# A change to a kernel

A Trainium2 kernel in raw Bass. Each change is traced through the code before it is run; then its result is given, and at the end why.

## The inputs

The reference program's inputs, by name, type and shape:

~~~text
x: float32 [4096, 128]
adj: float32 [4096, 4096]
L0_gnn_context: float32 [4096, 256]
L0_gnn_W_common: float32 [128, 256]
L0_gnn_w_left: float32 [128]
L0_gnn_b_left: float32 []
L0_gnn_w_right: float32 [128]
L0_gnn_b_right: float32 []
L0_ffn_Wr: float32 [128, 8]
L0_ffn_br: float32 [8]
L0_ffn_ln_g: float32 [8, 128]
L0_ffn_ln_b: float32 [8, 128]
L0_ffn_W1: float32 [8, 128, 512]
L0_ffn_b1: float32 [8, 512]
L0_ffn_W2: float32 [8, 512, 128]
L0_ffn_b2: float32 [8, 128]
~~~

## The kernel

This version passes the check below. Parts that the changes do not touch are left out, as marked.

~~~python
import concourse.bass as bass
from concourse import mybir
from contextlib import ExitStack
FP32 = mybir.dt.float32
FP32R = mybir.dt.float32r
U32 = mybir.dt.uint32
ALU = mybir.AluOpType
BF16 = mybir.dt.bfloat16
I32 = mybir.dt.int32
U8 = mybir.dt.uint8
ACT = mybir.ActivationFunctionType
AX_X = mybir.AxisListType.X
P = 128
N = 4096
D = 128
T = N // P
KC = 256 // P
IT = 4
G = T // IT
GI = IT * P
JC = 512
C = N // JC
# ... lines 23 to 25 left out
E = 8
H = 512
HB = H // P
DA = D + 1
SLOPE = 0.2
EPS = 1e-5
CT = 4
PAIRS = 4
XT = 8
# ... lines 35 to 39 left out
PW = D + 2
TR = 2 * P
REGION = N + TR
NT = 2 * N // TR + E - 1
EARLY = 16
OPENED = 32
LATE = 2 * E
UNROLL = 8
LAST = (NT - 1) // UNROLL
XS = 4
PADS = E * REGION
SPARE = NT - 2 * N // TR
class Count:
    def __init__(self, engine, sem):
        self.engine, self.sem, self.base, self.n = engine, sem, 0, 0
# ... lines 55 to 58 left out
    def mark(self, instruction):
        instruction.then_inc(self.sem, 1)
        self.n += 1
    def wait(self, but=0):
        self.engine.wait_ge(self.sem, self.base + self.n - but)
# ... lines 64 to 69 left out
def build(nc, x, adj, context, W_common, w_left, b_left, w_right, b_right,
          Wr, br, ln_g, ln_b, W1, b1, W2, b2, out):
    ctx = ExitStack()
    with ctx:
        def sb(name, shape, dt=FP32):
            return ctx.enter_context(nc.sbuf_tensor(name, shape, dt))
        def sem(name):
            return ctx.enter_context(nc.semaphore(name))
# ... lines 78 to 80 left out
        xt = sb("x_rows", [P, T, D])
# ... lines 82 to 88 left out
        ln_rows = sb("ln_and_b1_rows", [2 * E + E * HB, P])
        ln_cols = sb("ln_and_b1_columns", [P, 2 * E + E * HB])
        gcol, bcol, b1c = ln_cols[:, 0:E], ln_cols[:, E:2 * E], ln_cols[:, 2 * E:2 * E + E * HB]
        b2_row = sb("b2_row", [P, E * D])
# ... lines 93 to 98 stand in the diff
        wc_sb = sb("w_common", [P, KC * P])
        wlr = sb("w_left_right", [P, 2])
# ... lines 101 to 117 left out
        pm = sb("post_mean_scratch", [P, 2, 8, IT])
        y1 = sb("y1", [P, IT, D])
# ... lines 120 to 132 left out
        rden = sb("rden", [P, IT])
# ... lines 134 to 137 left out
        pay = sb("payload", [P, IT, 2, PW])
        padt = sb("padding", [P, 2 * E, PW])
        rows_of = sb("rows_per_expert", [P, E])
        full = sb("full_tiles", [P, 3, E])
        bounds = sb("tile_bounds", [P, 3 * E])
        starts = sb("tile_starts", [P, 3 * E])
        counts = sb("late_counts", [P, 2, LATE])
        past = sb("tiles_past", [P, LATE])
        upto = sb("up_to", [P, LATE, LATE])
# ... lines 147 to 160 left out
        w1e = sb("w1_of_tile", [P, 2, 2, H], FP32R)
        hT = sb("hidden_T", [P, 2, HB, TR])
        xs = sb("tile_rows", [P, XS, 2, PW])
        yb = sb("y_biased", [P, 2, 2, D])
        xT_hi = sb("tile_T_high", [P, 2, TR], FP32R)
        xT_lo = sb("tile_T_low", [P, 2, TR], FP32R)
        sb("rest_of_ring", [P, RING * IT * JC - 2 * 2 * H - 2 * HB * TR - XS * 2 * PW - 2 * 2 * TR - 2 * 2 * D])
        QT = T // 4
# ... lines 169 to 173 left out
        ps = ctx.enter_context(nc.psum_tensor("psum", [P, 8, 512], FP32))
        SUMS, TURN, Y_T, BETA = 0, 2, 6, 7
        MAXES = TURN + 1
        psH, psX, psY = 0, 4, (5, 7)
        ld_small, ld_x, ld_w1, ld_w2 = sem("ld_small"), [sem(f"ld_x{k}") for k in range(T // XT)], sem("ld_w1"), sem("ld_w2")
        ld_ctx = [sem(f"ld_ctx{k}") for k in range(T // CT)]
        ld_bias, ld_biases, ld_ln_rows = sem("ld_bias"), sem("ld_left_right_bias"), sem("ld_ln_rows")
        ln_cols_ps, ln_cols_ok, lefts = sem("ln_cols_ps"), sem("ln_cols_ok"), sem("lefts_done")
        adj_ld = [sem(f"adj_loaded{k}") for k in range(RING)]
        consts, rows_sb = sem("consts_ready"), sem("folded_rows_sb")
        dve_own, act_own, pool_own, pool_held = sem("dve_own"), sem("act_own"), sem("pool_own"), sem("pool_held")
        folded, folded_sb = sem("folded"), sem("folded_sb")
        ctxT_ps, ctxT_sb, ctxT_used = sem("ctxT_ps"), sem("ctxT_sb"), sem("ctxT_used")
        rowmax, maxes_ps, allmax, v_ready, beta_in, beta_ok = (
            sem(n) for n in ("rowmax", "row_maxima_everywhere", "allmax", "v_ready", "beta_in", "beta_row_ok"))
        brow_ps = sem("brow_ps")
        var_ready, rstd_ready = sem("var_ready"), sem("rstd_ready")
        tested_first, tested, turned, masked, p_free = (
            sem(n) for n in ("first_adj_tested", "adj_tested", "adj_turned", "masked", "p_free"))
        sums_free, first_sums = sem("sums_free"), sem("first_sums_done")
        y_ready, yT_ps, yT_sb, lg_ps, lg_in, lg_exp = (sem(n) for n in ("y_ready", "yT_ps", "yT_sb", "lg_ps", "lg_in", "lg_exp"))
        rden_ok, relu_ok, x_new, stats_ok, norm_ok = (sem(n) for n in ("rden_ok", "relu_ok", "x_new", "stats_ok", "norm_ok"))
        xn_ready, pay_ready, either_ok, rank_ps, slot_ok, scattered = (sem(n) for n in ("xn_ready", "pay_ready", "either_ok", "rank_ps", "slot_ok", "scattered"))
        lnb_ps, bias_ready, table_ok, pads_out = sem("lnb_ps"), sem("bias_ready"), sem("table_ok"), sem("pads_out")
# ... lines 198 to 204 stand in the diff
        h_ps, h_gelu, spares_set, spares_out = sem("h_ps"), sem("h_gelu"), sem("spares_set"), sem("spares_out")
        y_ps, y_added, y_gated, row_info = sem("y_ps"), sem("y_added"), sem("y_gated"), sem("row_info")
        sent = [sem(f"result_sent{k}") for k in range(UNROLL)]
        PIECES = ((0, 0, QT), (1, 0, QT), (2, 0, QT), (3, 0, QT // 2), (3, QT // 2, QT))
        res_ld, summed, stored = [sem(f"results_loaded{k}") for k in range(len(PIECES))], sem("summed"), sem("stored")
# ... lines 210 to 213 left out
        def wait_tested(engine, n):
            if n < EARLY_TESTS:
                engine.wait_ge(tested_first, n + 1)
            else:
                engine.wait_ge(tested, n - EARLY_TESTS + 1)
        def by_group(rows):
            return rows.rearrange("p (g i) d -> p g (i d)", i=IT)
        def steps(engine, body, before):
            for k in range(EARLY):
                for serve in before.get(k, ()):
                    serve()
                body(k // UNROLL, k % UNROLL)
            for serve in before.get(EARLY, ()):
                serve()
            with engine.Fori(EARLY // UNROLL, LAST) as h:
                for q in range(UNROLL):
                    body(h, q)
            for q in range(NT - UNROLL * LAST):
                for serve in before.get(UNROLL * LAST + q, ()):
                    serve()
                body(LAST, q)
# ... lines 235 to 240 left out
        def _(sp):
            def load(n):
                sp.dma_start(ring[:, n % RING], adj_v[n // C, n % C]).then_inc(adj_ld[n % RING], 16)
            def context_in(k):
                at = slice(CT * k, CT * (k + 1))
                sp.dma_start(by_group(ctx_sb[:, at]), context_v[:, k * CT // IT:(k + 1) * CT // IT]).then_inc(ld_ctx[k], 16)
            def x_in(k):
                at = slice(XT * k, XT * (k + 1))
# ... lines 249 to 259 left out
            for n in range(RING, G * C):
# ... lines 261 to 267 left out
                if n == 3 * C:
                    sp.wait_ge(ctxT_ps, PAIRS)
                    sp.wait_ge(lefts, 1)
                    sp.dma_start(w1.rearrange("p (e h) -> p e h", e=E), W1.rearrange("e d h -> d e h")).then_inc(ld_w1, 16)
                if n == 5 * C:
                    sp.wait_ge(lefts, 3)
                    sp.dma_start(w2.rearrange("p (e k d) -> p e k d", e=E, k=HB), W2.rearrange("e (k p) d -> p e k d", p=P)).then_inc(ld_w2, 16)
                wait_tested(sp, n - RING)
                load(n)
            def pads(e0, e1):
                sp.wait_ge(pads_known, 1)
                for e in range(e0, e1):
                    at = sp.value_load(pad_at[0:1, e:e + 1], min_val=e * REGION, max_val=e * REGION + N)
                    sp.dma_start(routed_rows[bass.ds(at, TR)].rearrange("(a p) w -> p a w", p=P), padt[:, 2 * e:2 * e + 2]).then_inc(pads_out, 16)
            def all_rows_out():
                sp.wait_ge(pads_out, 16 * E)
                sp.wait_ge(table_ok, 2)
                sp.wait_ge(scattered, 16 * 2 * T)
            wait_tested(sp, G * C - 1)
            sp.wait_ge(early_out, 1)
            sp.wait_ge(table_ok, 1)
            def rows_in(h, q):
                if not (isinstance(h, int) and UNROLL * h + q < XS):
# ... lines 291 to 297 stand in the diff
                for o in range(2):
                    sp.dma_start(res[k][:, o, t0:t1],
                                 results[o * N:(o + 1) * N].rearrange("(p t) d -> p t d", p=P)[:, QT * k + t0:QT * k + t1]).then_inc(res_ld[n], 16)
            def piece_out(n):
                k, t0, t1 = PIECES[n]
                sp.wait_ge(summed, n + 1)
                sp.dma_start(out_v[:, (QT * k + t0) // IT:(QT * k + t1) // IT], by_group(res[k][:, 0, t0:t1])).then_inc(stored, 16)
            for q in range(UNROLL):
                sp.wait_ge(sent[q], 32 * (OPENED // UNROLL))
# ... lines 307 to 309 left out
            for q in range(UNROLL):
                sp.wait_ge(sent[q], 32 * ((NT - q + UNROLL - 1) // UNROLL))
# ... lines 312 to 315 left out
            sp.wait_ge(stored, 16 * len(PIECES))
        @block.gpsimd
        def _(pool):
# ... lines 319 to 358 left out
            def x_moments(k):
                pool.wait_ge(x_stats, k + 1)
                at = slice(XT * k, XT * (k + 1))
# ... lines 362 to 372 left out
            def post_moments(g, k):
                pool.wait_ge(stats_ok, 2 * g + (k + 1))
                moments([post_stats[:, k, :, n] for n in range(6)], [pm[:, k, n] for n in range(8)], IT, norm_ok, 4 * g + 2 * k)
# ... lines 376 to 409 left out
            def low_w1(e):
                at = slice(e * H, (e + 1) * H)
                pool.wait_ge(w1_high, e + 1)
                nc.gpsimd.tensor_tensor(w1[:, at], w1[:, at], w1_hi[:, at], ALU.subtract).then_inc(w1_split, 1)
            def last_power(k):
                pool.wait_ge(last_var, k + 1)
                nc.gpsimd.tensor_tensor(pm[:, k, 6], pm[:, k, 3], half[:, 0:IT], ALU.pow).then_inc(norm_ok, 2)
            x_moments(2)
            x_moments(3)
            pool.dma_start(wr_sb[:], Wr).then_inc(ld_bias, 16)
            pool.dma_start(ln_rows[0:E], ln_g).then_inc(ld_ln_rows, 16)
            pool.dma_start(ln_rows[E:2 * E], ln_b).then_inc(ld_ln_rows, 16)
            pool.dma_start(ln_rows[2 * E:2 * E + E * HB], b1.rearrange("e (j p) -> (e j) p", p=P)).then_inc(ld_ln_rows, 16)
            pool.dma_start(br_row[:], br.rearrange("(a e) -> a e", a=1).broadcast_to([P, E])).then_inc(ld_bias, 16)
            pool.dma_start(b2_row[:], b2.rearrange("(a e) d -> a (e d)", a=1).broadcast_to([P, E * D])).then_inc(ld_bias, 16)
            for g in range(G - 1):
                post(g)
            scatter(G - 2, 0)
            scatter(G - 2, 1)
# ... lines 429 to 435 stand in the diff
            def last_rows():
                destinations(G - 1, G - 1 + ROWS_AT)
                scatter(G - 1, 0)
                scatter(G - 1, 1)
            def last_rows_too():
                scatter(G - 1, 2)
                scatter(G - 1, 3)
            def send(h, q):
                pool.wait_ge(y_gated, UNROLL * h + (q + 1))
                carry_wait(UNROLL * h + (q + G - (1 if isinstance(h, int) and UNROLL * h + q < ROWS_AT else 0)))
# ... lines 446 to 452 stand in the diff
            def test(n):
                act.wait_ge(adj_ld[n % RING], 16 * (n // RING + 1))
                if n >= RING:
                    act.wait_ge(turned, n - RING + 1)
                for k in range(2):
                    at = slice(k * IT // 2, (k + 1) * IT // 2)
# ... lines 459 to 466 left out
            nc.scalar.activation(wrows[:, 1], ps[:, 4, 0:KC * P], ACT.Copy).then_inc(rows_sb, 1)
            for n in range(PAIRS):
# ... lines 469 to 471 left out
                nc.scalar.activation(ctxT[:, n % 2], ps[:, 5 + n % 2], ACT.Copy).then_inc(ctxT_sb, 1)
            act.wait_ge(folded, 3)
            nc.scalar.activation(wrows[:, 0], ps[:, 2, 0:KC * P], ACT.Copy).then_inc(rows_sb, 1)
            act.wait_ge(allmax, 1)
            nc.scalar.activation(xh[:, :, D], lr[:, 1], ACT.Exp, bias=rmax[:, 3:4], scale=SLOPE).then_inc(v_ready, 1)
            nc.scalar.activation(wv[:], lr[:, 1], ACT.Exp, bias=rmax[:, 2:3], scale=1.0 - SLOPE).then_inc(v_ready, 1)
            def beta_exp(g):
# ... lines 479 to 481 left out
                nc.scalar.activation(beta_row[:, g % 2], ps[:, BETA], ACT.Exp, scale=SLOPE - 1.0).then_inc(beta_ok, 1)
            def save_sums(g):
                for k, (s, n) in enumerate(((first_sums, g + 1), (p_free, (g + 1) * NB))):
                    act.wait_ge(s, n)
                    nc.scalar.activation(gsum[:, 2 * k:2 * k + 2].rearrange("p b d -> p (b d)"),
                                         ps[:, SUMS + k, 0:2 * DA], ACT.Copy).then_inc(sums_free, 1)
            def post_relu(g):
                act.wait_ge(rden_ok, g + 1)
# ... lines 490 to 500 stand in the diff
                last.then_inc(y_ready, 1)
# ... lines 502 to 512 stand in the diff
                own(last)
                nc.scalar.activation(pay[:, :, 1, 0:D], pay[:, :, 0, 0:D], ACT.Copy).then_inc(xn_ready, 1)
            def post_exp(g):
                act.wait_ge(lg_in, g + 1)
                nc.scalar.activation(lg[:], lgs[:], ACT.Exp).then_inc(lg_exp, 1)
            def normal_x(k):
                act.wait_ge(x_norm_ok, 2 * k)
                for t in range(XT * k, XT * (k + 1)):
                    nc.scalar.activation(xh[:, t, 0:D], xt[:, t], ACT.Identity, scale=ms[:, 6, t:t + 1], bias=ms[:, 7, t:t + 1]).then_inc(xh_ok, 1)
            def scale_w1(e):
                act.wait_ge(lnb_ps, e + 1)
                at = slice(e * H, (e + 1) * H)
                nc.scalar.activation(w1[:, at], w1[:, at], ACT.Copy, scale=gcol[:, e:e + 1]).then_inc(w1_scaled, 1)
            def high_w1(e):
                act.wait_ge(w1_scaled, e + 1)
# ... lines 528 to 533 stand in the diff
            def first_group():
                for n in (1, 2):
                    test(n)
# ... lines 537 to 544 left out
                for n in range(7, C + TEST_AHEAD):
                    test(n)
            def group(g):
                for c in range(C):
                    if g * C + c + TEST_AHEAD < G * C:
# ... lines 550 to 555 stand in the diff
                        beta_exp(g + 1)
                    if c >= 6 and 0 <= 2 * (g - W1_GROUP) + c - 6 < E:
                        scale_w1(2 * (g - W1_GROUP) + c - 6)
                        high_w1(2 * (g - W1_GROUP) + c - 6)
            beta_exp(0)
# ... lines 561 to 567 stand in the diff
                act.wait_ge(x_turned, UNROLL * h + (q + 1))
                nc.scalar.activation(xT_hi[:, q % 2], ps[:, psX, 0:TR], ACT.Copy).then_inc(xT_sb, 1)
            def gelu(h, q):
                e = act.value_load(table[0:1, 0, bass.ds(UNROLL * h + q, 1)], min_val=0, max_val=E - 1)
                if not (isinstance(h, int) and UNROLL * h + q < 2):
# ... lines 573 to 579 stand in the diff
                act.wait_ge(y_added, UNROLL * h + (q + 1))
                for a in range(2):
                    last = nc.scalar.activation(yo[:, q, a], yb[:, q % 2, a], ACT.Copy, scale=gq[:, q, a:a + 1])
                last.then_inc(y_gated, 1)
# ... lines 584 to 590 stand in the diff
                if exists(h, q + 2):
# ... lines 592 to 601 stand in the diff
        @block.vector
        def _(dve):
            own = Count(dve, dve_own)
            def centre(a, n):
# ... lines 606 to 613 left out
                nc.vector.tensor_scalar(m[4], m[0], 1.0 / D, EPS, ALU.mult, ALU.add).then_inc(var_ready, 1)
            dve.wait_ge(folded, 2)
            nc.vector.tensor_copy(wck[:].rearrange("p k o -> p (k o)"), ps[:, 1, 0:2 * KC]).then_inc(folded_sb, 1)
# ... lines 617 to 630 left out
            def test(n):
                dve.wait_ge(adj_ld[n % RING], 16 * (n // RING + 1))
                for k in range(2):
                    at = slice(k * IT // 2, (k + 1) * IT // 2)
# ... lines 635 to 640 left out
            def left_of(t):
# ... lines 642 to 644 left out
                if t % XT == XT - 1:
                    at = slice(t + 1 - XT, t + 1)
# ... lines 647 to 674 left out
            def post_sums(g):
                dve.wait_ge(sums_free, 2 * g + 2)
                nc.vector.reciprocal(rden[:], gsum[:, :, D]).then_inc(rden_ok, 1)
# ... lines 678 to 687 left out
            def post_logits(g):
                dve.wait_ge(lg_ps, g + 1)
                own.mark(nc.vector.tensor_tensor(lg[:], ps[:, Y_T, 0:IT * E].rearrange("p (i e) -> p i e", i=IT),
                                                 br_row[:].unsqueeze(1).broadcast_to([P, IT, E]), ALU.add))
# ... lines 692 to 706 left out
            def post_chosen(g):
                dve.wait_ge(norm_ok, 4 * g + 3)
                own.wait()
# ... lines 710 to 712 left out
                nc.vector.tensor_tensor(either[:], chosen[:, :, 0], chosen[:, :, 1], ALU.add).then_inc(either_ok, 1)
                own.mark(nc.vector.tensor_tensor(pay[:, :, :, D + 1], top[:, :, 0:2],
                                                 rtop[:].unsqueeze(2).broadcast_to([P, IT, 2]), ALU.mult))
            def post_slots(g):
# ... lines 717 to 720 left out
                own.mark(nc.vector.tensor_tensor(picked[:], chosen[:], place[:].unsqueeze(2).broadcast_to([P, IT, 2, E]), ALU.mult))
            def post_slots_out(g):
                own.wait()
                own(nc.vector.tensor_reduce(slotf[:], picked[:], AX_X, ALU.add))
                nc.vector.tensor_copy(slot[:], slotf[:]).then_inc(slot_ok, 1)
            def fold_b1(e):
# ... lines 727 to 736 stand in the diff
                v = [post_stats[:, k, :, n] for n in range(6)]
                m = [pm[:, k, n] for n in range(8)]
                own.mark(nc.vector.tensor_tensor(m[0], v[1], v[4], ALU.add))
                own.mark(nc.vector.tensor_tensor(m[1], v[1], v[4], ALU.subtract))
                own(nc.vector.tensor_tensor(m[2], v[2], v[5], ALU.add))
                own.mark(nc.vector.tensor_scalar(m[5], m[0], -0.5, None, ALU.mult))
                own(nc.vector.tensor_tensor(m[3], m[1], m[1], ALU.mult))
                own(nc.vector.scalar_tensor_tensor(m[4], m[3], D / 4.0, m[2], ALU.mult, ALU.add))
                nc.vector.tensor_scalar(m[3], m[4], 1.0 / D, EPS, ALU.mult, ALU.add).then_inc(last_var, 1)
# ... lines 746 to 752 stand in the diff
            def count_tiles(over):
                own.wait()
                own.mark(nc.vector.tensor_scalar(tiles_i[:, 0], rows_of[:], float(over), None, ALU.add))
            def shift_tiles():
                own.wait()
                own.mark(nc.vector.tensor_scalar(tiles_i[:, 1], tiles_i[:, 0], TR.bit_length() - 1, None, ALU.logical_shift_right))
            def tiles_to(to):
                own.wait()
                own.mark(nc.vector.tensor_copy(to, tiles_i[:, 1]))
            def up_to(each, n):
                own.wait()
                own.mark(nc.vector.tensor_tensor(sums_upto[:, 0:n, 0:n], each.unsqueeze(1).broadcast_to([P, n, n]), upto[:, 0:n, 0:n], ALU.mult))
            def sum_up_to(to, n):
                own.wait()
                own.mark(nc.vector.tensor_reduce(to, sums_upto[:, 0:n, 0:n], AX_X, ALU.add))
            def skip_of_early():
                own.wait()
                own.mark(nc.vector.tensor_scalar(full[:, 2], full[:, 0], -float(TR), float(REGION), ALU.mult, ALU.add))
            def early_left():
                own.wait()
                own.mark(nc.vector.tensor_tensor(taken[:, 0], full[:, 0], full[:, 1], ALU.subtract))
            def early_left_too():
                own.wait()
                own.mark(nc.vector.tensor_scalar(taken[:, 1], taken[:, 0], float(EARLY), None, ALU.add))
            def take_early():
# ... lines 778 to 781 left out
            def compare_tiles(ends, m, n):
                own.wait()
                own.mark(nc.vector.tensor_tensor(cmp_of(0, m, n), kk[:, 0:n].unsqueeze(1).broadcast_to([P, m, n]),
                                                 ends.unsqueeze(2).broadcast_to([P, m, n]), ALU.is_ge))
            def compare_skips(skips, m, n):
                own.wait()
                own.mark(nc.vector.tensor_tensor(cmp_of(1, m, n), cmp_of(0, m, n), skips.unsqueeze(2).broadcast_to([P, m, n]), ALU.mult))
            def sum_compared(m, n):
                own.wait()
                for k in range(2):
                    own.mark(nc.vector.tensor_reduce(tab[:, k, 0:n], cmp_of(k, m, n).rearrange("p e n -> p n e"), AX_X, ALU.add))
            def fill_table(k0, n, expert):
                own.wait()
                own.mark(nc.vector.scalar_tensor_tensor(tab[:, 2, 0:n], kk[:, 0:n], float(TR), tab[:, 1, 0:n], ALU.mult, ALU.add))
                own.mark(nc.vector.tensor_scalar(table[:, 0, k0:k0 + n], tab[:, expert, 0:n], float(E - 1), None, ALU.min))
            def fill_early():
# ... lines 798 to 808 stand in the diff
                        22: post_logits, 23: post_logits_max, 25: post_top, 26: post_which, 27: post_chosen,
                        30: post_slots, 31: post_slots_out}
            LN_STATS = {0: 8, 1: 12, 6: 16, 7: 20, 12: 24, 13: 28}
            def turned_mask(b):
                return ps[:, TURN + b // JB % RING].bitcast(U8).rearrange("p (i k) -> p k i", k=JB)[:, b % JB]
            LEFT_AT = (1, 5, 7, 9, 14, 16, 17, 21)
            def group(g):
                for b in range(NB):
                    B = g * NB + b
                    if g == 0:
                        if b < XT:
                            normal(b)
                        if b in LN_STATS:
                            stats_of(LN_STATS[b])
                    elif b in services:
                        services[b](g - 1)
                    if g < 3 and (b >= 16 if g == 0 else b in LEFT_AT):
                        if g == 0 and b % 2 == 0:
                            left_of(XT + (b - 16) // 2)
                        if g:
                            left_of(XT * (g + 1) + LEFT_AT.index(b))
                    if g == G - 1 and b in early_table:
                        early_table[b]()
                    if b == 28 and 0 <= g - W1_GROUP < E // 2:
                        fold_b1(2 * (g - W1_GROUP))
                    if b % JB == 0:
                        dve.wait_ge(turned, B // JB + 1)
                    if b == 0:
                        dve.wait_ge(beta_ok, g + 1)
                    if B >= DEEP:
# ... lines 839 to 851 stand in the diff
                count_rows()
                count_tiles(TR - 1)
                shift_tiles()
                tiles_to(bounds[:, 2 * E:3 * E])
            def late_counts():
                own.wait()
# ... lines 858 to 865 left out
            def compare_last():
                compare_tiles(past[:], LATE, NT - EARLY)
                compare_skips(counts[:, 1], LATE, NT - EARLY)
            def sum_last():
# ... lines 870 to 873 left out
            def fill_last():
# ... lines 875 to 878 left out
            def fetch_w1(h, q):
                e = dve.value_load(table[0:1, 0, bass.ds(UNROLL * h + q, 1)], min_val=0, max_val=E - 1)
                if not (isinstance(h, int) and UNROLL * h + q < 2):
                    dve.wait_ge(h_ps, UNROLL * h + (q - 1))
                nc.vector.tensor_copy(w1e[:, q % 2, 0], w1_hi[:, bass.ds(e * H, H)])
                nc.vector.tensor_copy(w1e[:, q % 2, 1], w1[:, bass.ds(e * H, H)]).then_inc(w1_there, 1)
            def low_part(h, q):
                dve.wait_ge(xT_sb, UNROLL * h + (q + 1))
                nc.vector.tensor_tensor(xT_lo[:, q % 2], ps[:, psX, 0:TR], xT_hi[:, q % 2].bitcast(FP32), ALU.subtract).then_inc(x_low, 1)
            def info(h, q):
                if not (isinstance(h, int) and h == 0):
                    dve.wait_ge(sent[q], 32 * h)
                dve.wait_ge(xs_ld[q % XS], 16 * (UNROLL // XS) * h + 16 * (q // XS + 1))
                nc.vector.tensor_copy(dq[:, q], xs[:, q % XS, :, D])
                nc.vector.tensor_copy(gq[:, q], xs[:, q % XS, :, D + 1]).then_inc(row_info, 1)
            def out_y(h, q):
                e = dve.value_load(table[0:1, 0, bass.ds(UNROLL * h + q, 1)], min_val=0, max_val=E - 1)
                dve.wait_ge(y_ps, UNROLL * h + (q + 1))
                if not (isinstance(h, int) and UNROLL * h + q < 2):
# ... lines 898 to 912 stand in the diff
                    out_y(*shifted(h, q, -1))
                if exists(h, q + 2):
                    fetch_w1(*shifted(h, q, 2))
# ... lines 916 to 926 stand in the diff
                own.mark(nc.vector.tensor_tensor(res[k][:, 0, t0:t1], res[k][:, 0, t0:t1], res[k][:, 1, t0:t1], ALU.add))
            def add_rows(n):
                k, t0, t1 = PIECES[n]
# ... lines 930 to 939 stand in the diff
        def _(pe):
            pe.wait_ge(ld_small, 3 * 16)
            def folded_row(o):
                nc.tensor.matmul(ps[:, 2 + 2 * o, 0:KC * P], wlr[:, o:o + 1].broadcast_to([P, P]), wc_sb[:],
# ... lines 944 to 950 left out
            pe.wait_ge(consts, 2)
# ... lines 952 to 995 left out
            def add_up(g, b):
# ... lines 997 to 1002 left out
                for i in range(IT):
                    if b == 0 and i % 2 == 0 and g:
                        pe.wait_ge(sums_free, 2 * (g - 1) + (i // 2 + 1))
                    at = ps[:, SUMS + i // 2, (i % 2) * DA:(i % 2 + 1) * DA]
# ... lines 1007 to 1011 left out
            def post_T(g):
                pe.wait_ge(y_ready, g + 1)
                for i in range(IT):
                    last = nc.tensor.transpose(ps[:, Y_T, i * P:(i + 1) * P], y1[:, i], ident[:])
                last.then_inc(yT_ps, 1)
            def post_logits(g):
                pe.wait_ge(yT_sb, g + 1)
                for i in range(IT):
                    last = nc.tensor.matmul(ps[:, Y_T, i * E:(i + 1) * E], yT[:, i * P:(i + 1) * P], wr_sb[:], start=True, stop=True)
                last.then_inc(lg_ps, 1)
            def post_ranks(g):
                pe.wait_ge(either_ok, g + 1)
                at = ps[:, Y_T, 64:64 + (IT + 1) * E]
                nc.tensor.matmul(at[:, 0:IT * E], before[:], either[:].rearrange("p i e -> p (i e)"), start=True, stop=False,
                                 skip_group_check=True)
                for k in range(1, IT + 1):
                    last = nc.tensor.matmul(at[:, k * E:(IT + 1) * E], onesb[:], either[:, 0:IT + 1 - k].rearrange("p i e -> p (i e)"),
                                            start=False, stop=(k == IT), skip_group_check=True)
                last.then_inc(rank_ps, 1)
            def fold(e):
                if e == 0:
                    pe.wait_ge(ld_w1, 16)
                for j in range(HB):
# ... lines 1035 to 1040 stand in the diff
                        turn((g * NB + b + AHEAD) // JB)
                    add_up(g, b)
                    if g:
                        if b == 16:
                            post_T(g - 1)
                        if b == 18:
                            post_logits(g - 1)
                        if b == 27:
                            post_ranks(g - 1)
                    if g == 2 and b == 2:
                        pe.wait_ge(beta_ok, g + 1)
                        pe.wait_ge(ld_ln_rows, 3 * 16)
                        rows = 2 * E + E * HB
                        nc.tensor.transpose(ps[:, BETA, 0:rows], ln_rows[:], ident[0:rows, 0:rows]).then_inc(ln_cols_ps, 1)
                    if b == 10 and g < G - 1:
                        beta_rows(g + 1)
                    if b in (21, 22) and 0 <= g - W1_GROUP < E // 2:
# ... lines 1058 to 1063 stand in the diff
            pe.wait_ge(rows_sb, 2)
# ... lines 1065 to 1088 stand in the diff
                if not (isinstance(h, int) and UNROLL * h + q < 2):
                    pe.wait_ge(y_added, UNROLL * h + (q - 1))
                for a in range(2):
                    for j in range(HB):
                        last = nc.tensor.matmul(ps[:, psY[q % 2], a * D:(a + 1) * D], hT[:, q % 2, j, a * P:(a + 1) * P],
                                                w2[:, bass.ds(e * H + j * D, D)], start=(j == 0), stop=(j == HB - 1))
# ... lines 1095 to 1102 stand in the diff
                if exists(h, q + 2):
                    rows_T(*shifted(h, q, 2))
# ... lines 1105 to 1111 stand in the diff
        'L0_gnn_b_right', 'L0_ffn_Wr', 'L0_ffn_br', 'L0_ffn_ln_g', 'L0_ffn_ln_b', 'L0_ffn_W1', 'L0_ffn_b1',
        'L0_ffn_W2', 'L0_ffn_b2']
# ... lines 1114 to 1129 left out
~~~

## The check

Each version is built for the chip and then run in the instruction-level simulator with its race detector on. The run must end, and the outputs must be finite and agree with the reference within bounds. A version can fail by a data race, a semaphore race, a deadlock, NaN or inf, wrong values, a read of memory that it has not written, or a refusal by the build. The simulator fills memory that was never written with NaN and refuses most reads of bytes that still belong to an earlier tile.

## Change 1, to the kernel above

~~~diff
--- before.py
+++ after.py
@@ -93,6 +93,7 @@
         pbuf = sb("p_buf", [P, DEEP, GI])
         gsum = sb("graph_sums", [P, IT, DA])
         ident = sb("ident", [P, P])
+        warm = sb("warm", [P, 1])
         ones = sb("ones", [P, P])
         onesb = sb("ones_bf16", [P, P], BF16)
         before = sb("before", [P, P], BF16)
@@ -198,7 +199,7 @@
         xs_ld = [sem(f"rows_loaded{k}") for k in range(XS)]
         x_turned, xT_sb = sem("x_turned"), sem("xT_sb")
         w1_high, w1_split, x_low = sem("w1_high"), sem("w1_split"), sem("x_low")
-        w1_there, last_var, last_bias = sem("w1_there"), sem("last_var"), sem("last_bias")
+        w1_there, last_var = sem("w1_there"), sem("last_var")
         w1_scaled, pads_known = sem("w1_scaled"), sem("pads_known")
         early_out = sem("early_rows_out")
         x_stats, x_norm_ok, xh_first, xh_ok = sem("x_stats"), sem("x_norm_ok"), sem("xh_first"), sem("xh_ok")
@@ -291,7 +292,7 @@
                     sp.wait_ge(row_info, UNROLL * h + (q + 1 - XS))
                 at = sp.value_load(table[0:1, 1, bass.ds(UNROLL * h + q, 1)], min_val=0, max_val=PADS + (SPARE - 1) * TR)
                 sp.dma_start(xs[:, q % XS], routed_rows[bass.ds(at, TR)].rearrange("(a p) w -> p a w", p=P)).then_inc(xs_ld[q % XS], 16)
-            steps(sp, rows_in, {12: (lambda: pads(0, 3),), 13: (lambda: pads(3, 6),), 14: (lambda: pads(6, E),),
+            steps(sp, rows_in, {13: (lambda: pads(0, 3),), 14: (lambda: pads(3, 6),), 15: (lambda: pads(6, E),),
                                 EARLY: (all_rows_out,)})
             def piece_in(n):
                 k, t0, t1 = PIECES[n]
@@ -429,7 +430,7 @@
             last_power(0)
             scatter(G - 2, 2)
             scatter(G - 2, 3)
-            ROWS_AT = 5
+            ROWS_AT = 10
             def second_power():
                 pool.wait_ge(scattered, 16 * 2 * IT * (G - 1))
                 last_power(1)
@@ -446,7 +447,7 @@
                 for a in range(2):
                     pool.indirect_dma_start(out=results, out_offset=bass.IndirectOffsetOnAxis(ap=dq[:, q, a:a + 1], axis=0),
                                             in_=yo[:, q, a], in_offset=None).then_inc(sent[q], 16)
-            steps(pool, send, {2: (second_power,), ROWS_AT: (last_rows,), ROWS_AT + 1: (last_rows_too,)})
+            steps(pool, send, {1: (second_power,), ROWS_AT: (last_rows,), ROWS_AT + 1: (last_rows_too,)})
         @block.scalar
         def _(act):
             own = Count(act, act_own)
@@ -490,11 +491,8 @@
                 for i in range(IT):
                     last = nc.scalar.activation(y1[:, i], gsum[:, i, 0:D], ACT.Relu, scale=rden[:, i:i + 1])
                 last.then_inc(relu_ok, 1)
-            def post_norm(g, last=False):
-                if last:
-                    act.wait_ge(last_bias, 1)
-                else:
-                    act.wait_ge(norm_ok, 4 * g + 2)
+            def post_norm(g):
+                act.wait_ge(norm_ok, 4 * g + 2)
                 for i in range(IT):
                     last = nc.scalar.activation(y1[:, i], xt[:, bass.ds(IT * g + i, 1)].rearrange("p a d -> p (a d)"), ACT.Identity,
                                                 scale=pm[:, 0, 6, i:i + 1], bias=pm[:, 0, 7, i:i + 1])
@@ -502,11 +500,8 @@
             def post_T(g):
                 act.wait_ge(yT_ps, g + 1)
                 nc.scalar.activation(yT[:], ps[:, Y_T], ACT.Copy).then_inc(yT_sb, 1)
-            def post_tokens(g, last=False):
-                if last:
-                    act.wait_ge(last_bias, 2)
-                else:
-                    act.wait_ge(norm_ok, 4 * g + 4)
+            def post_tokens(g):
+                act.wait_ge(norm_ok, 4 * g + 4)
                 for i in range(IT):
                     last = nc.scalar.activation(pay[:, i, 0, 0:D], y1[:, i], ACT.Identity,
                                                 scale=pm[:, 1, 6, i:i + 1], bias=pm[:, 1, 7, i:i + 1])
@@ -528,6 +523,8 @@
                 at = slice(e * H, (e + 1) * H)
                 nc.scalar.activation(w1_hi[:, at].bitcast(FP32R), w1[:, at], ACT.Copy).then_inc(w1_high, 1)
             services = {0: (save_sums,), 1: (post_relu,), 3: (post_norm,), 4: (post_T,), 5: (post_exp,), 6: (post_tokens,)}
+            def gelu_table():
+                nc.scalar.activation(warm[:], ident[:, 0:1], ACT.Gelu)
             def ln_columns():
                 act.wait_ge(ln_cols_ps, 1)
                 nc.scalar.activation(ln_cols[:], ps[:, BETA, 0:2 * E + E * HB], ACT.Copy).then_inc(ln_cols_ok, 1)
@@ -550,6 +547,8 @@
                         test(g * C + c + TEST_AHEAD)
                     for serve in services.get(c, ()):
                         serve(g - 1)
+                    if g == G - 1 and c == 6:
+                        gelu_table()
                     if g == 2 and c == 1:
                         ln_columns()
                     if c == 3 and g < G - 1:
@@ -561,7 +560,6 @@
             first_group()
             for g in range(1, G):
                 group(g)
-            save_sums(G - 1)
             def turn_out(h, q):
                 if not (isinstance(h, int) and UNROLL * h + q < 2):
                     act.wait_ge(h_ps, UNROLL * h + (q - 1))
@@ -573,7 +571,7 @@
                     act.wait_ge(y_ps, UNROLL * h + (q - 1))
                 act.wait_ge(h_ps, UNROLL * h + (q + 1))
                 for j in range(HB):
-                    last = nc.scalar.activation(hT[:, q % 2, j], ps[:, psH + 2 * (q % 2) + j // 2, (j % 2) * TR:(j % 2 + 1) * TR],
+                    last = nc.scalar.activation(hT[:, q % 2, j], ps[:, psH + 2 * ((q + 1) % 2) + j // 2, (j % 2) * TR:(j % 2 + 1) * TR],
                                                 ACT.Gelu, bias=b1c[:, bass.ds(e * HB + j, 1)])
                 last.then_inc(h_gelu, 1)
             def gate(h, q):
@@ -584,7 +582,7 @@
             act.wait_ge(bias_ready, E // 2)
             act.wait_ge(table_ok, 1)
             turn_out(0, 0)
-            post_relu(G - 1)
+            save_sums(G - 1)
             turn_out(0, 1)
             def step(h, q):
                 gelu(h, q)
@@ -592,10 +590,8 @@
                     turn_out(*shifted(h, q, 2))
                 if exists(h, q - 1):
                     gate(*shifted(h, q, -1))
-            between = {2: (lambda: post_norm(G - 1, last=True),),
-                       3: (lambda: post_T(G - 1),),
-                      5: (lambda: post_exp(G - 1),),
-                      6: (lambda: post_tokens(G - 1, last=True),),
+            between = {5: (lambda: post_T(G - 1),),
+                      7: (lambda: post_exp(G - 1),),
                       EARLY: (lambda: act.wait_ge(table_ok, 2),)}
             steps(act, step, between)
             gate((NT - 1) // UNROLL, (NT - 1) % UNROLL)
@@ -727,10 +723,32 @@
                 dve.wait_ge(lnb_ps, e + 2)
                 at = slice(e * HB, (e + 2) * HB)
                 nc.vector.tensor_tensor(b1c[:, at], b1c[:, at], ps[:, BETA, at], ALU.add).then_inc(bias_ready, 1)
-            def post_x(g):
-                dve.wait_ge(relu_ok, g + 1)
-                rows = slice(IT * g, IT * (g + 1))
+            def last_relu():
+                dve.wait_ge(rden_ok, G)
+                dve.wait_ge(xn_ready, G - 1)
+                dve.wait_ge(x_new, G - 1)
+                dve.wait_ge(yT_ps, G - 1)
+                own.wait()
+                for i in range(IT):
+                    own.mark(nc.vector.tensor_scalar(y1[:, i], gsum[:, i, 0:D], rden[:, i:i + 1], 0.0, ALU.mult, ALU.max))
+            def last_x():
+                own.wait()
+                rows = slice(IT * (G - 1), IT * G)
                 nc.vector.tensor_tensor(xt[:, rows], xt[:, rows], y1[:], ALU.add).then_inc(x_new, 1)
+            def last_norm():
+                own.wait()
+                for i in range(IT):
+                    last = nc.vector.tensor_scalar(y1[:, i], xt[:, IT * (G - 1) + i], pm[:, 0, 6, i:i + 1], pm[:, 0, 7, i:i + 1],
+                                                   ALU.mult, ALU.add)
+                last.then_inc(y_ready, 1)
+            def last_tokens():
+                own.wait()
+                for i in range(IT):
+                    own.mark(nc.vector.tensor_scalar(pay[:, i, 0, 0:D], y1[:, i], pm[:, 1, 6, i:i + 1], pm[:, 1, 7, i:i + 1],
+                                                     ALU.mult, ALU.add))
+            def last_tokens_too():
+                own.wait()
+                nc.vector.tensor_copy(pay[:, :, 1, 0:D], pay[:, :, 0, 0:D]).then_inc(xn_ready, 1)
             def post_moments(g, k):
                 post_stats_of(g, k, 0)
                 post_stats_of(g, k, 2)
@@ -746,7 +764,7 @@
             def post_bias(g, k):
                 m = [pm[:, k, n] for n in range(8)]
                 dve.wait_ge(norm_ok, 4 * g + (2 * k + 2))
-                nc.vector.tensor_tensor(m[7], m[5], m[6], ALU.mult).then_inc(last_bias, 1)
+                own.mark(nc.vector.tensor_tensor(m[7], m[5], m[6], ALU.mult))
             def count_rows():
                 own.wait()
                 own.mark(nc.vector.tensor_tensor(rows_of[:], carry[:], region0[:], ALU.subtract))
@@ -798,11 +816,11 @@
                 own.wait()
                 nc.vector.tensor_copy(table[:, 1, 0:EARLY], tab[:, 2, 0:EARLY]).then_inc(table_ok, 1)
             early_table = {1: count_rows, 2: lambda: count_tiles(0), 3: shift_tiles, 5: lambda: tiles_to(full[:, 0]),
-                           6: lambda: count_tiles(TR - 1), 7: shift_tiles, 8: lambda: tiles_to(bounds[:, E:2 * E]),
-                           9: lambda: up_to(full[:, 0], E), 10: lambda: sum_up_to(full[:, 1], E), 11: skip_of_early,
-                           14: early_left, 15: early_left_too, 16: take_early, 17: lambda: compare_tiles(full[:, 1], E, EARLY),
-                           18: lambda: compare_skips(full[:, 2], E, EARLY), 21: lambda: sum_compared(E, EARLY),
-                           24: lambda: fill_table(0, EARLY, 0), 28: fill_early}
+                           6: lambda: up_to(full[:, 0], E), 7: lambda: sum_up_to(full[:, 1], E), 8: skip_of_early,
+                           9: lambda: compare_tiles(full[:, 1], E, EARLY), 10: lambda: compare_skips(full[:, 2], E, EARLY),
+                           11: lambda: sum_compared(E, EARLY), 14: lambda: fill_table(0, EARLY, 0), 15: fill_early,
+                           16: lambda: count_tiles(TR - 1), 17: shift_tiles, 18: lambda: tiles_to(bounds[:, E:2 * E]),
+                           21: early_left, 24: early_left_too, 28: take_early}
             services = {4: post_sums,
                         12: lambda g: post_stats_of(g, 0, 0), 13: lambda g: post_stats_of(g, 0, 2),
                         19: lambda g: post_stats_of(g, 1, 0), 20: lambda g: post_stats_of(g, 1, 2),
@@ -839,13 +857,9 @@
                         dve.wait_ge(p_free, B + 1 - DEEP)
                     nc.vector.scalar_tensor_tensor(pbuf[:, b % DEEP], beta_row[:, g % 2], wv[:, b:b + 1],
                                                    turned_mask(b), ALU.max, ALU.mult).then_inc(masked, 1)
+                    if g == G - 1 and b == 29:
+                        first_w1()
             dve.wait_ge(v_ready, 2)
-            for g in range(G):
-                if g == 1:
-                    dve.wait_ge(ld_bias, 3 * 16)
-                    dve.wait_ge(consts, 10)
-                group(g)
-            post_sums(G - 1)
             def count_last():
                 own.wait()
                 nc.vector.tensor_copy(pad_at[:], carry[:]).then_inc(pads_known, 1)
@@ -898,15 +912,21 @@
                     dve.wait_ge(y_gated, UNROLL * h + (q - 1))
                 nc.vector.tensor_tensor(yb[:, q % 2], ps[:, psY[q % 2], 0:2 * D].rearrange("p (a d) -> p a d", a=2),
                                         b2_row[:, bass.ds(e * D, D)].unsqueeze(1).broadcast_to([P, 2, D]), ALU.add).then_inc(y_added, 1)
-            wait_tested(dve, G * C - 1)
-            dve.wait_ge(table_ok, 1)
-            dve.wait_ge(w1_split, E)
-            fetch_w1(0, 0)
+            def first_w1():
+                wait_tested(dve, G * C - 1)
+                dve.wait_ge(table_ok, 1)
+                dve.wait_ge(w1_split, E)
+                fetch_w1(0, 0)
+            for g in range(G):
+                if g == 1:
+                    dve.wait_ge(ld_bias, 3 * 16)
+                    dve.wait_ge(consts, 10)
+                group(g)
             low_part(0, 0)
-            post_x(G - 1)
             fetch_w1(0, 1)
+            post_sums(G - 1)
             low_part(0, 1)
-            post_moments(G - 1, 0)
+            last_relu()
             def step(h, q):
                 info(h, q)
                 if exists(h, q - 1):
@@ -916,11 +936,11 @@
                     low_part(*shifted(h, q, 2))
             def serve(*at):
                 return [lambda b=b: services[b](G - 1) for b in at]
-            between = {2: (lambda: post_bias(G - 1, 0),), 3: (lambda: post_moments(G - 1, 1),),
-                      4: serve(22, 23), 5: (lambda: post_bias(G - 1, 1), *serve(25, 26, 27)), 6: serve(30, 31),
-                      7: (count_last,), 8: (late_counts,), 9: (compare_last,),
-                       10: (sum_last,), 11: (fill_last,),
-                       NT - 2: (lambda: add_pair(0),), NT - 1: (lambda: add_rows(0),)}
+            between = {1: (last_x,), 2: (lambda: post_moments(G - 1, 0),), 3: (lambda: post_bias(G - 1, 0), last_norm),
+                       4: (lambda: post_moments(G - 1, 1),), 6: (*serve(22, 23), lambda: post_bias(G - 1, 1)), 7: (last_tokens,),
+                       8: (*serve(25, 26, 27), last_tokens_too), 10: (*serve(30, 31), count_last),
+                       11: (late_counts,), 12: (compare_last,), 13: (sum_last, fill_last),
+                      NT - 2: (lambda: add_pair(0),), NT - 1: (lambda: add_rows(0),)}
             def add_pair(n):
                 k, t0, t1 = PIECES[n]
                 dve.wait_ge(res_ld[n], 32)
@@ -930,10 +950,8 @@
                 own.wait()
                 nc.vector.tensor_tensor(res[k][:, 0, t0:t1], res[k][:, 0, t0:t1], xt[:, QT * k + t0:QT * k + t1], ALU.add).then_inc(summed, 1)
             steps(dve, step, between)
-            add_pair(1)
-            add_rows(1)
             out_y(LAST, NT - UNROLL * LAST - 1)
-            for n in range(2, len(PIECES)):
+            for n in range(1, len(PIECES)):
                 add_pair(n)
                 add_rows(n)
         @block.tensor
@@ -1035,6 +1053,26 @@
                     last = nc.tensor.matmul(ps[:, BETA, e * HB + j:e * HB + j + 1],
                                             w1[:, e * H + j * P:e * H + (j + 1) * P], bcol[:, e:e + 1], start=True, stop=True)
                 last.then_inc(lnb_ps, 1)
+            def rows_T(h, q):
+                pe.wait_ge(xs_ld[q % XS], 16 * (UNROLL // XS) * h + 16 * (q // XS + 1))
+                if not (isinstance(h, int) and UNROLL * h + q < 1):
+                    pe.wait_ge(x_low, UNROLL * h + q)
+                for a in range(2):
+                    last = nc.tensor.transpose(ps[:, psX, a * P:(a + 1) * P], xs[:, q % XS, a, 0:D], ident[:])
+                last.then_inc(x_turned, 1)
+            def up(h, q):
+                pe.wait_ge(w1_there, UNROLL * h + (q + 1))
+                pe.wait_ge(x_low, UNROLL * h + (q + 1))
+                if not (isinstance(h, int) and UNROLL * h + q < 2):
+                    pe.wait_ge(h_gelu, UNROLL * h + (q - 1))
+                if isinstance(h, int) and UNROLL * h + q == 1:
+                    pe.wait_ge(sums_free, 2 * G)
+                for j in range(HB):
+                    at = ps[:, psH + 2 * ((q + 1) % 2) + j // 2, (j % 2) * TR:(j % 2 + 1) * TR]
+                    for n, (part, rows) in enumerate(((0, xT_hi), (0, xT_lo), (1, xT_hi))):
+                        last = nc.tensor.matmul(at, w1e[:, q % 2, part, j * P:(j + 1) * P], rows[:, q % 2],
+                                                start=(n == 0), stop=(n == 2))
+                last.then_inc(h_ps, 1)
             def group(g):
                 for b in range(NB):
                     if (b + AHEAD) % JB == 0 and g * NB + b + AHEAD < G * NB:
@@ -1058,6 +1096,8 @@
                         if b == 21 and g < G - 1:
                             pe.wait_ge(beta_ok, g + 2)
                         fold(2 * (g - W1_GROUP) + b - 21)
+                    if g == G - 1 and b == 29:
+                        rows_T(0, 0)
             pe.wait_ge(rowmax, 1)
             nc.tensor.transpose(ps[:, MAXES, 0:P], rmax[:, 0:1].broadcast_to([P, P]), ident[:]).then_inc(maxes_ps, 1)
             beta_rows(0)
@@ -1065,24 +1105,6 @@
             turn(0)
             for g in range(G):
                 group(g)
-            def rows_T(h, q):
-                pe.wait_ge(xs_ld[q % XS], 16 * (UNROLL // XS) * h + 16 * (q // XS + 1))
-                if not (isinstance(h, int) and UNROLL * h + q < 1):
-                    pe.wait_ge(x_low, UNROLL * h + q)
-                for a in range(2):
-                    last = nc.tensor.transpose(ps[:, psX, a * P:(a + 1) * P], xs[:, q % XS, a, 0:D], ident[:])
-                last.then_inc(x_turned, 1)
-            def up(h, q):
-                pe.wait_ge(w1_there, UNROLL * h + (q + 1))
-                pe.wait_ge(x_low, UNROLL * h + (q + 1))
-                if not (isinstance(h, int) and UNROLL * h + q < 2):
-                    pe.wait_ge(h_gelu, UNROLL * h + (q - 1))
-                for j in range(HB):
-                    at = ps[:, psH + 2 * (q % 2) + j // 2, (j % 2) * TR:(j % 2 + 1) * TR]
-                    for n, (part, rows) in enumerate(((0, xT_hi), (0, xT_lo), (1, xT_hi))):
-                        last = nc.tensor.matmul(at, w1e[:, q % 2, part, j * P:(j + 1) * P], rows[:, q % 2],
-                                                start=(n == 0), stop=(n == 2))
-                last.then_inc(h_ps, 1)
             def down(h, q):
                 e = pe.value_load(table[0:1, 0, bass.ds(UNROLL * h + q, 1)], min_val=0, max_val=E - 1)
                 pe.wait_ge(h_gelu, UNROLL * h + (q + 1))
@@ -1095,8 +1117,6 @@
                 last.then_inc(y_ps, 1)
             pe.wait_ge(ld_w2, 16)
             pe.wait_ge(table_ok, 1)
-            pe.wait_ge(sums_free, 2 * G)
-            rows_T(0, 0)
             rows_T(0, 1)
             up(0, 0)
             def step(h, q):
@@ -1105,7 +1125,7 @@
                 if exists(h, q + 1):
                     up(*shifted(h, q, 1))
                 down(h, q)
-            between = {3: (lambda: post_T(G - 1),), 4: (lambda: post_logits(G - 1),), 6: (lambda: post_ranks(G - 1),),
+            between = {4: (lambda: post_T(G - 1),), 5: (lambda: post_logits(G - 1),), 9: (lambda: post_ranks(G - 1),),
                       EARLY - 1: (lambda: pe.wait_ge(table_ok, 2),)}
             steps(pe, step, between)
 _INS = ['x', 'adj', 'L0_gnn_context', 'L0_gnn_W_common', 'L0_gnn_w_left', 'L0_gnn_b_left', 'L0_gnn_w_right',
~~~

### Trace

1. Hunks in order. `warm` [P, 1] is added. Semaphore `last_bias` is dropped. SP pads move to 13/14/15. `ROWS_AT` goes 5 to 10 and `second_power` 2 to 1. ACT loses the `last=` branches, gains `gelu_table`, and moves `save_sums(G - 1)` after `turn_out(0, 0)`; `post_relu`, `post_norm` and `post_tokens` of the last group go. `gelu` and `up` use bank pair `(q + 1) % 2`. DVE gains `last_relu`, `last_x`, `last_norm`, `last_tokens`, `last_tokens_too`; the early table is reordered; `first_w1` runs at b == 29; `between` is respaced; `out_y(LAST, ...)` precedes `add_pair(1)`. PE runs `rows_T(0, 0)` at b == 29, moves the `sums_free` wait into `up` of tile 1, and respaces its services.

2. `warm` and the Gelu. `nc.scalar.activation(warm[:], ident[:, 0:1], ACT.Gelu)` reads `ident`, which PE has long used for transposes. ACT's tests in group 7 wait on `turned`, an increment from PE, so the write of `ident` lies behind it. Nothing reads `warm`. The column is 4 bytes per partition; the full SBUF total cannot be formed from the printed lines.

3. PSUM for `rows_T(0, 0)`. The TURN banks start at 2, with Y_T = 6, so four banks 2..5 fit; NB = 32 and JB = 4 are consistent with C = 8. Chunk 62 lies in bank 2 + 62 % 4 = 4 and is read by DVE at b = 24..27. Does the transpose into psX = 4 at b = 29 meet such a read? It follows `add_up(7, 29)`, which consumes the block DVE writes at b = 29, after b = 27. DVE is then on bank 5 (chunk 63), a different bank. The printed part of `add_up` lacks its `masked` wait, but its operand needs it.

4. PSUM for `up`. Tile 0 now uses banks 2 and 3, chunks 60 and 61, read at b = 16..23. `up(0, 0)` waits `w1_there` 1, sent by DVE after mask 29. Tile 1 uses banks 0 and 1, the SUMS banks, and `pe.wait_ge(sums_free, 2 * G)` stands before it. Tile 2 returns to 2 and 3 after `h_gelu` 1. `gelu` reads `psH + 2 * ((q + 1) % 2)`, the same pair. UNROLL is 8, so parity survives in the loop. Down of tile 0 takes bank 5, and PE has by then consumed mask 31.

5. Start-up order. ACT: `turn_out(0, 0)`, `save_sums(7)`, `turn_out(0, 1)`. DVE: `low_part(0, 0)`, `fetch_w1(0, 1)`, `post_sums(7)`, `low_part(0, 1)`. PE: `rows_T(0, 1)` on `x_low` 1, `up(0, 0)`. ACT gets `x_turned` 1 from b = 29 and `p_free` 256 from the end of the group; DVE gets `sums_free` 16 before it needs `xT_sb` 2. No cycle.

6. Can `first_w1` block for ever at b = 29? It waits for all tests, `table_ok` 1 (now b = 15) and `w1_split` 8. `w1_high` 7 and 8 come from ACT at c = 6, 7, needing `lnb_ps` from PE at b = 21, 22 and norm results from b = 20; none needs DVE past 29. `low_w1(6)` and `low_w1(7)` are called by Pool in lines left out. If they stood behind a wait for `slot_ok` of group 6, which DVE sends at b = 31, there would be a cycle. The deciding order is unseen. The ring is free for `w1e` by `wait_tested(dve, G * C - 1)`.

7. PE at b = 29 waits `xs_ld[0]`, from SP after `early_out` 1 and `table_ok` 1. DVE's masks 30 and 31 need only `p_free` 31 - DEEP and 32 - DEEP of this group, and PE has released 30. So a late `early_out` delays PE but does not by itself stop DVE. `early_out`'s increment is left out.

8. Early table. Positions 6..15 run product, sum, skip, compare, sum, fill from `full[:, 0]`, each after `own.wait()`. `count_tiles(TR - 1)` at 16 reuses `tiles_i` after `tiles_to(full[:, 0])` at 5. `early_left` at 21 still finds `full[:, 0]` and `full[:, 1]`. `take_early` at 28 is late, but `late_counts` runs only at step 11.

9. Last relu. `last_relu` writes `y1`; older readers include Pool's or DVE's x addition, PE's transpose and ACT's tokens. Waits `x_new` 7, `yT_ps` 7 and `xn_ready` 7 cover those, and `rden_ok` 8 covers the reciprocal. `last_x` follows `own.wait()`. Scalars are [P, 1] fp32 with an fp32 immediate, which the Trainium skill's VectorE page on scalar operands allows.

10. Norm chain. Step 2 sends `last_var` 1; Pool's `last_power(0)` precedes its sends and gives `norm_ok` 30; step 3 waits it, marks m[7], and `last_norm` begins with `own.wait()`. `y_ready` reaches 8 from DVE; ACT's seventh lies before `xn_ready` 7, so the increments are ordered. Step 4 gives `last_var` 2. Pool at k = 1 needs only `y_gated` 1, then scattered 16*2*4*7 = 896 and `last_var` 2. All seven groups' scatters are issued before the sends.

11. Cross-engine services. PE k = 4 transposes on `y_ready` 8 (DVE k = 3). ACT k = 5 copies; PE k = 5 multiplies. Before ACT k = 5, gate of tile 3 needs DVE step 4, whose `low_part` of tile 6 needs ACT step 4 only. DVE step 5 needs `xT_sb` 8, given by ACT step 5 after PE's `rows_T(0, 7)`; these follow their k = 5 services, which do not need DVE step 5. DVE k = 6 takes `lg_ps` 8, ACT k = 7 the exp, DVE k = 8 `either_ok`, PE k = 9 ranks, DVE k = 10 slots. Each is met.

12. Payload. Does `last_tokens` overwrite `pay` while group 6 is scattered? `second_power` waits 896 before `norm_ok` 32, which `post_bias(G - 1, 1)` waits at step 6; tokens are written at 7. The second copy waits for own marks at 8 and then increments `xn_ready`.

13. Pool, SP and late table. `send` in `carry_wait` and `last_rows` in `destinations` use the same `ROWS_AT`; 10 stays below EARLY, where h is an integer. DVE step 9 needs `sent[1]` 32, issued after `second_power`, which needs DVE k = 4. Pool k = 10 needs slots from DVE k = 10. SP k = 13 needs `pads_known` from DVE k = 10. The table's second half is at k = 13, and DVE first loads entry 16 in step 14. Is that `value_load` behind the write? `fill_table` marks row 0; `fill_early` waits own after it; `fill_last` is left out, and the printed sibling suggests the same wait. PE waits at 15 and ACT at 16, before their own first loads of entry 16.

14. `relu_ok` gets no eighth increment, and its printed waiter `post_x` is gone. No printed wait on `last_bias` remains. The tail adds piece 1 after the last `out_y`, only relaxing order.

15. Weighing. No printed line gives a failure. The riskiest new access is `rows_T(0, 0)` with `first_w1` inside group 7: the bank is closed by mask order and the ring by `wait_tested(dve, G * C - 1)`. A deadlock through the unseen place of `low_w1` on Pool is the main remaining risk, followed by the unseen tail of `fill_last`. The forecast is a pass.

Verdict before the run: it passes the check (chance of passing: 77 in 100).

### Result

The version passed the check. It also gave the right result on a Trainium2 chip.

## Why change 1 passed

A near version failed with a data race:

~~~text
RaceCondition: Single-core race (core 0)
READ(rden) without proper synchronization with prior op WRITE(rden) which is DVE instruction #652, but this READ is only synchronized with DVE instructions through #649.
Prior Instruction I-5166 : DVE Reciprocal wait:S[sums_free]>=16 out=[dt.float32@rden_set:[[4, 128], [1, 4]]] in=[dt.float32@graph_sums_set+128:[[516, 128], [129, 4]]]  update:S[rden_ok]++1
[cut]
~~~

From that version to this one:

~~~diff
--- before.py
+++ after.py
@@ -431,5 +431,5 @@
             scatter(G - 2, 2)
             scatter(G - 2, 3)
-            ROWS_AT = 8
+            ROWS_AT = 10
             def second_power():
                 pool.wait_ge(scattered, 16 * 2 * IT * (G - 1))
@@ -591,5 +591,5 @@
                 if exists(h, q - 1):
                     gate(*shifted(h, q, -1))
-            between = {4: (lambda: post_T(G - 1),),
+            between = {5: (lambda: post_T(G - 1),),
                       7: (lambda: post_exp(G - 1),),
                       EARLY: (lambda: act.wait_ge(table_ok, 2),)}
@@ -725,4 +725,5 @@
                 nc.vector.tensor_tensor(b1c[:, at], b1c[:, at], ps[:, BETA, at], ALU.add).then_inc(bias_ready, 1)
             def last_relu():
+                dve.wait_ge(rden_ok, G)
                 dve.wait_ge(xn_ready, G - 1)
                 dve.wait_ge(x_new, G - 1)
@@ -938,7 +939,6 @@
             between = {1: (last_x,), 2: (lambda: post_moments(G - 1, 0),), 3: (lambda: post_bias(G - 1, 0), last_norm),
                        4: (lambda: post_moments(G - 1, 1),), 6: (*serve(22, 23), lambda: post_bias(G - 1, 1)), 7: (last_tokens,),
-                       8: (*serve(25, 26), last_tokens_too), 9: serve(27), 10: serve(30, 31),
-                      11: (count_last,), 12: (late_counts,), 13: (compare_last,),
-                       14: (sum_last, fill_last),
+                       8: (*serve(25, 26, 27), last_tokens_too), 10: (*serve(30, 31), count_last),
+                       11: (late_counts,), 12: (compare_last,), 13: (sum_last, fill_last),
                       NT - 2: (lambda: add_pair(0),), NT - 1: (lambda: add_rows(0),)}
             def add_pair(n):
@@ -1126,5 +1126,5 @@
                     up(*shifted(h, q, 1))
                 down(h, q)
-            between = {4: (lambda: post_T(G - 1),), 5: (lambda: post_logits(G - 1),), 10: (lambda: post_ranks(G - 1),),
+            between = {4: (lambda: post_T(G - 1),), 5: (lambda: post_logits(G - 1),), 9: (lambda: post_ranks(G - 1),),
                       EARLY - 1: (lambda: pe.wait_ge(table_ok, 2),)}
             steps(pe, step, between)
~~~

The riskiest line is `last_relu`, where the last group's ReLU moved to the Vector engine. It reads `rden[:, i:i + 1]`, which `nc.vector.reciprocal(rden[:], gsum[:, :, D]).then_inc(rden_ok, 1)` writes on the same engine. That increment goes to `rden_ok`, not to `dve_own`, so `own.wait()` in `last_relu` does not cover it. The new `dve.wait_ge(rden_ok, G)` does: each group adds one, and 8 can come only from the last reciprocal.

The near version lacked that line. Its message names the Reciprocal waiting for `sums_free` 16 as the prior write, #652, and a reader of `rden` synchronised only through #649. The cut text does not name the reader, but in the printed code only `last_relu` reads `rden` after the reciprocal that waits for `sums_free` 16.

Before the change, ACT's `post_relu` had `act.wait_ge(rden_ok, g + 1)`; moving the work dropped it. The rule, that same-engine program order does not cover a read after a write, comes from the Trainium skill's VectorE page, in its part on DRAIN, and from the message. That page also measured one intervening DVE op as removing the stale read, and `low_part(0, 1)` stands between here, so harm on the chip is doubtful; the near version's chip run is not shown. The other hunks respace services and are not tied to this message.

The trace in hindsight. The forecast was right. Step 9 decided it: "`rden_ok` 8 covers the reciprocal" names the very wait whose absence failed nearby, though without saying that `own.wait()` would miss it. The closing step ranked bank and ring reuse above this read. Step 6 rested on the left-out place of `low_w1`, step 7 on the left-out increment of `early_out`, step 13 on a guess about `fill_last`, and steps 3 and 4 on left-out values of JB and RING. The pass settles for the simulator that `first_w1` does not deadlock and that `fill_last` is ordered; the chip run gave the right result.

To carry over. When an operation moves onto the engine that produces its operand, check that the wait for that operand moves too, or that the engine's own-count wait really counts the producing instruction or a later compute instruction of that engine; an increment that goes to another semaphore is not in that count.
